# A change to a kernel

A Trainium2 kernel in raw Bass. Each change is traced through the code before it is run; then its result is given, and at the end why.

## The inputs

The reference program's inputs, by name, type and shape:

~~~text
L0_attn_x: float32 [8, 1024, 512]
L0_attn_norm_g: float32 [512]
L0_attn_norm_b: float32 [512]
L0_attn_Wq: float32 [512, 1024]
L0_attn_Wkv: float32 [512, 2048]
L0_attn_q_scale: float32 [64]
L0_attn_k_scale: float32 [64]
L0_attn_null_kv: float32 [16, 4, 64]
L0_attn_Wout: float32 [1024, 512]
L0_ffn_attn_mask: bool [2048, 2048]
L0_ffn_Wg: float32 [512, 16]
L0_ffn_Wq: float32 [16, 512, 64]
L0_ffn_bq: float32 [16, 64]
L0_ffn_Wkv: float32 [16, 512, 128]
L0_ffn_bkv: float32 [16, 128]
L0_ffn_Wo: float32 [16, 64, 512]
L0_ffn_bo: float32 [512]
L0_ffn_ln_g: float32 [512]
L0_ffn_ln_b: float32 [512]
~~~

## The kernel

This version passes the check below. Parts that the changes do not touch are left out, as marked.

~~~python
from contextlib import ExitStack
import numpy as np
import concourse.bass as bass
from concourse import mybir
F32 = mybir.dt.float32
F32R = mybir.dt.float32r
F16 = mybir.dt.float16
BF16 = mybir.dt.bfloat16
I32 = mybir.dt.int32
ALU = mybir.AluOpType
ACT = mybir.ActivationFunctionType
AXX = mybir.AxisListType.X
AXXY = mybir.AxisListType.XY
RMAX = bass.bass_isa.ReduceOp.max
P = 128
NB, N, DIM, H, DH = 8, 1024, 512, 16, 64
NT = N // P
KC = DIM // P
NP = H // 2
NU = NB * NP
NV20 = 20
SL = 48
BL = SL * NP
EPS = 1e-5
XS = 64.0
WS = 1024.0
QA = 1024.0
KA = 1024.0
CS = 1024.0
AS = 2048.0
WC = 388
VS = 16384.0
NEG = -1e30
LOW = -3e38
SLOPES = [2.0 ** (-0.5 * (i + 1)) for i in range(H)]
PIECES = [(qt, c) for qt in range(NT) for c in range(1 + qt // 4)]
STEPS = [(qc, [(kt, 0)]) if kt < 4 * qc + 2 else (qc, [(kt, 0), (kt + 1, 256)]) for qc in range(2) for kt in range(4 * qc + 3)]
NS = len(STEPS)
PL_POOL = (0, 4, 7)
W_PIECE = [45, 46, 48, 57, 64, 66, 70, 74, 77, 82, 84, 91]
W_MAX = [46, 49, 52, 57, 63, 64, 69, 74, 82, 82, 84, 91]
W_SCORE = [91, 94, 100, 105, 108, 114, 118, 122, 126, 132]
W_PLOW = [97, 100, 101, 108, 115, 116, 122, 128, 133, 135]
W_VALUE = [100, 105, 105, 115, 120, 127, 136, 136, 139, 140]
W_ON = [108, 144]
W_OTS = [109, 150]
W_OTL = [111, 151]
W_OTT = [112, 151]
W_OP = [117, 120, 139, 142, 153, 154, 163, 170]
W_ADD = [115, 121, 141, 146, 158, 158, 163, 177]
W_PROJ = [z for z in [-1, 7, 12, 23, 28, 32, 40, 43] for k in range(KC)]
W_KV = [2, 7, 13, 23, 29, 34, 41, 44]
W_VL = [3, 10, 15, 23, 27, 35, 42, 46]
W_STRIP = [29, 42]
W_SQ = [10, 27, 42, 48]
W_SS = [13, 23, 39, 49]
W_POW = [18, 30, 47, 53]
W_TP = [36, 45, 56, 69]
W_HI = [24, 35, 52, 58]
W_LO = [27, 39, 56, 65]
W_ROWS = [50, 94]
W_SHIFT = [69, 91]
W_CTP = [75, 99]
W_NX = [73, 95]
W_NL = [76, 102]
W_NTT = [80, 103]
W_XA = [-98, -94, -90, -86, -82, -78, -74, -70]
W_STAT = [-94, -90, -86, -82, -78, -74, -70, -66]
W_XB = [-60, -49, -37, -36, -23, -13, -11, 8]
W_XF = [-49, -47, -32, -28, -13, 1, 12, 21]
W_XH = [-44, -41, -28, -15, -12, 4, 14, 22]
W_XL = [-36, -36, -26, -8, -5, 9, 29, 34]
W_XTP = [-33, -30, -22, 4, 10, 20, 22, 41]
W_SMALL = [-63, -60, -58, -57, -53]
W_VSC = [-27]
W_BASE = [74, 85, 98, 103, 107, 125, 136, 152]
W_BN = [80, 85, 102, 113, 119, 132, 151, 167]
W_BM = [88, 93, 101, 114, 123, 140, 158, 177]
W_BA = [88, 97, 108, 122, 137, 145, 165, 184]
HOLD = [4.6, 5.2, 7.1]
LATE_ACT = [0, 1, 5, 6, 9, 10, 15, 16, 18, 24, 25, 27, 32, 33, 38, 39]
LATE_DVE = [1, 2, 6, 7, 10, 11, 16, 17, 19, 25, 26, 28, 33, 34, 39, 40]
SLOTS = range(-4, SL * NU + 200)
def due(slot, when, units=NU, period=SL):
    out = []
    for i, off in enumerate(when):
        if (slot - off) % period == 0 and 0 <= (slot - off) // period < units:
            out.append(((slot - off) // period, i))
    return sorted(out)
def due_base(slot, when, first):
    out = [(0, t) for t in range(NT) if SL + 6 * t + first == slot]
    return out + [(b, t) for b, t in due(slot, when, NB, BL) if b]
def width(m):
    qc, blocks = STEPS[m]
    kt, off = blocks[-1]
    return off + 512 - P * max(kt - 4 * qc, 0)
def due_ln(slot, when):
    return [(b, i) for b, i in due(slot, when, NB, BL) if b]
def due_op(slot, when):
    return [(u, t) for u, t in due(slot, when) if u % 2]
def ring_order():
    at, before = {}, {}
    last, read = [None] * 3, [-BL] * 3
    def take(slot, *who):
        i = read.index(min(read))
        at[who], before[who] = i, last[i]
        last[i], read[i] = who, slot
# ... lines 108 to 114 left out
def fused_block(nc, x, norm_g, norm_b, Wq, Wkv, q_scale, k_scale, null_kv, Wout, ln_g, ln_b, out):
    with ExitStack() as ctx:
        def sb(name, shape, dt):
            return ctx.enter_context(nc.sbuf_tensor(name, shape, dt))
        def mk(name):
            return ctx.enter_context(nc.semaphore(name))
        PS = ctx.enter_context(nc.psum_tensor("PS", [P, 8, 512], F32))
        SB, AV, PJ = PS[:, 0:2, :], PS[:, 2:4, 0:264], PS[:, 4, 0:WC]
        WH = sb("WH", [P, KC, NP, WC], F16)
        WL = sb("WL", [P, KC, NP, WC], F16)
        WO = sb("WO", [P, 2, NP, DIM], F16)
        XT = sb("XT", [P, 8, N], F16)
        AR = sb("AR", [P, 12880], F32)
        KQ = AR[:, 0:4096].bitcast(F16).rearrange("p (s j n) -> p s j n", s=2, j=4)
        V = AR[:, 4096:6736].bitcast(F16).rearrange("p (t j c) -> p t j c", t=NV20, j=2)
        PR = AR[:, 6736:8784].rearrange("p (s h n) -> p s h n", s=2, h=2)
        PH = AR[:, 8784:10320].bitcast(F16).rearrange("p (s h n) -> p s h n", s=3, h=2)
        PL = AR[:, 10320:11856].bitcast(F16).rearrange("p (s h n) -> p s h n", s=3, h=2)
        CT = AR[:, 11856:12880].bitcast(F16).rearrange("p (s n) -> p s n", s=2)
        KH, QH, KL, QL = 0, 1, 2, 3
        ACC = sb("ACC", [P, NT, DIM], F32)
        OTF = sb("OT", [P, 2, N], F32)
        OT = OTF[:, :, :].rearrange("p a n -> p (a n)").bitcast(F16).rearrange("p (u c j n) -> p u c j n", u=2, c=2, j=2)
        OTOK = sb("OTOK", [P, 4, P], F32)
        OTK = sb("OTK", [P, 2, 4, P], F16)
        DS = sb("DS", [P, N], BF16)
        STF = sb("STR", [P, 2 * N], F32)
        ST = STF[:, :].bitcast(BF16).rearrange("p (s h n) -> p s h n", s=2, h=2)
        BQR = sb("BQR", [P, NP, 132], BF16)
        LG = sb("LG", [P, DIM], F32)
        LB = sb("LB", [P, DIM], F32)
        XW = sb("XW", [P, 2, DIM], F32)
        XB = sb("XB", [P, DIM], F32)
        XHL = sb("XHL", [P, 2, 8, P], F16)
        QKB = sb("QKB", [P, 3, 2, 264], F32)
        QKH = QKB[:, :, :, :].rearrange("p i t c -> p (i t c)").bitcast(F16).rearrange("p (i t c) -> p i t c", i=3, t=2)
        SQ2 = sb("SQ", [P, 2, 512], F32)
        SQ = SQ2[:, 0, :]
        CTK = sb("CTK", [P, 2, 4, P], F16)
        AL = sb("AL", [P, 8, P], F16)
        W2R = sb("W2R", [P, DH], F32)
        IDF = sb("IDF", [P, P], F32)
        IDB = sb("IDB", [P, P], BF16)
        TRI = sb("TRI", [P, P], BF16)
        ONB = sb("ONB", [P, P], BF16)
        CB = sb("CB", [P, 4, H], F32)
        NBM = sb("NBM", [P, NT, H, 2], BF16)
        NB3 = sb("NB3", [P, 2, H, 2], F32)
        VNT = sb("VNT", [P, NP, 264], F16)
        PNX = sb("PNX", [P, 2, 256], F16)
        PNT = sb("PNT", [P, 2, 2, P], F16)
        PN = sb("PN", [P, 4, 4], F32)
        NSC = sb("NSC", [P, 2, NT, 4], F32)
        MX = sb("MX", [P, 2, 4, 2, 4], F32)
        MM = sb("MM", [P, 8], F32)
        SS = sb("SS", [P, 2, 8], F32)
        RN = sb("RN", [P, 2, 8], F32)
        CL = sb("CL", [P, 2, NT, 4], F32)
        HALF = sb("HALF", [P, 8], F32)
        TWO = sb("TWO", [P, 8], F32)
        RL = sb("RL", [P, 2, 4], F32)
        BN = sb("BN", [P, 6], F32)
        MV = sb("MV", [P, 2, NT, 2], F32)
        RX = sb("RX", [P, 2, 5, NT], F32)
        VSC = sb("VSC", [P, 2, 2, NT], F32)
        BCB = OTF[:, 1, 0:512].rearrange("p (k c) -> p k c", k=KC)
        QS = OTF[:, 1, 512:640].rearrange("p (a c) -> p a c", a=2)
        ONE = OTF[0:8, 1, 640:768]
        GC = OTF[:, 1, 768:772]
        BC = OTF[:, 1, 772:776]
        AM = OTF[:, 1, 776:792]
        GS = OTF[:, 1, 792:796]
        DG = OTF[0:8, 1, 796:804]
        M8 = OTF[0:8, 1, 804:805]
        MSK = sb("MSK", [P, 16], F32)
        BQN = sb("BQN", [P, 2, NP, 4], F32)
        SLP = sb("SLP", [P, 1], F32)
        SLV = sb("SLV", [P, H], F32)
        SLG = sb("SLG", [P, H], F32)
        SC = sb("SC", [P, 16], F32)
        SIG, ISIG = SC[:, 2:3], SC[:, 3:4]
        ISQ, ISO = SC[:, 10:11], SC[:, 12:13]
# ... lines 197 to 203 left out
        WOS = AR[:, 6736:10832].rearrange("p (j n) -> p j n", j=8)
        WLF = WL[:, :, :, :].rearrange("p a b c -> p (a b c)").bitcast(F32)
        IOI = WLF[:, 5120:5184].bitcast(I32)
        IOF = WLF[:, 5184:5248]
        W2 = SQ[:, 400:464]
        WQT = WLF[:, 0:4096].rearrange("p (j n) -> p j n", j=NP)
        VST = STF[:, :].rearrange("p (j q c) -> p j q c", j=NP, c=64)
        HV = VST.rearrange("p j q c -> p q j c")
        VNF = VNT[:, :, :].rearrange("p j (q c) -> p j q c", c=66)
        NK = SQ[0:32, 0:128]
        NV = SQ[0:32, 128:192]
        NKT = SQ[:, 192:224].rearrange("p (j h n) -> p j h n", j=NP, h=2)
        RNK = SQ[0:32, 224:226]
        WNF = SQ[:, 256:384].rearrange("p (k j c) -> p k j c", k=KC, c=4)
        QM = SQ[:, 384:400].rearrange("p (a k) -> p a k", k=KC)
        BQA = OTOK[:, :, :]
        BQB = XB[:, :].rearrange("p (j c) -> p j c", c=128)
        DI = OTF[:, 0, :].bitcast(I32)
        ALF = OTF[:, 0, :]
        ALR = AL[:, :, :].rearrange("p j k -> p (j k)")
        def wq(j):
            if j < 2:
                return WQ0[:, :, 128 * j:128 * j + 128]
            if j < 6:
                return WQ1[:, :, 128 * j - 256:128 * j - 128]
            return WQ2[:, :, 128 * j - 768:128 * j - 640]
        LATE = [(z, j0, j1, off, k) for z, j0, j1, off in ((WK1, 2, 8, 0), (WV1, 2, 8, 260), (WQ1, 2, 6, 128), (WQ2, 6, 8, 128))
                for k in range(KC)]
        def late(i):
            z, j0, j1, off, k = LATE[i]
            scale = GS[:, k:k + 1] if off == 128 else AM[:, 1:2]
            src = z[:, k, :].rearrange("p (j c) -> p j c", c=128)
            return src, scale, WH[:, k, j0:j1, off:off + 128], WL[:, k, j0:j1, off:off + 128]
        BIAS = [(BQA[:, 0:2, :], BQR[:, 0:2, 0:128]), (BQN[:, 0, :, :], BQR[:, :, 128:132]),
                (BQA[:, 2:4, :], BQR[:, 2:4, 0:128]), (BQB, BQR[:, 4:8, 0:128])]
        s_xin = [mk("s_xin0"), mk("s_xin1")]
        s_wout, s_nv, s_small, s_kn, s_lgb = (mk("s_" + z) for z in ("wout", "nv", "small", "kn", "lgb"))
        s_wq0, s_wq1, s_wq2, s_wk0, s_wk1, s_wv0, s_wv1 = (mk("s_" + z) for z in ("wq0", "wq1", "wq2", "wk0", "wk1", "wv0", "wv1"))
        s_pc, s_dc, s_sc, s_msk, s_bqp, s_slp, s_ala = (mk("s_" + z) for z in ("pc", "dc", "sc", "msk", "bqp", "slp", "ala"))
        s_id, s_io, s_sig, s_slv, s_ald = (mk("s_" + z) for z in ("id", "io", "sig", "slv", "ald"))
        s_nks, s_nkr, s_nk, s_nkt, s_nkc, s_wqt, s_wqe = (mk("s_" + z) for z in ("nks", "nkr", "nk", "nkt", "nkc", "wqt", "wqe"))
        s_wn, s_wnf, s_bcb, s_vz, s_bq, s_bqn, s_bqe = (mk("s_" + z) for z in ("wn", "wnf", "bcb", "vz", "bq", "bqn", "bqe"))
        s_am, s_amt, s_dg, s_amb, s_wact, s_spl, s_tri = (mk("s_" + z) for z in ("am", "amt", "dg", "amb", "wact", "spl", "tri"))
        s_bqr, s_al, s_vsa, s_vn, s_scd, s_won, s_woh = (
            mk("s_" + z) for z in ("bqr", "al", "vsa", "vn", "scd", "won", "woh"))
        s_ready, s_ds = mk("s_ready"), mk("s_ds")
        s_x = [mk("s_x0"), mk("s_x1")]
        s_bx = [mk("s_bx0"), mk("s_bx1")]
        s_stat, s_rx, s_xf, s_xh, s_xl = (mk("s_" + z) for z in ("stat", "rx", "xf", "xh", "xl"))
        s_xt = [mk("s_xt0"), mk("s_xt1")]
        s_ct = [mk("s_ct0"), mk("s_ct1")]
        s_proj, s_kvev, s_vl, s_sq, s_ss, s_rn = (mk("s_" + z) for z in ("proj", "kvev", "vl", "sq", "ss", "rn"))
        s_nsc, s_t1, s_hi, s_lo = (mk("s_" + z) for z in ("nsc", "t1", "hi", "lo"))
        s_kq = [mk(f"s_kq{g}") for g in range(4)]
        s_str, s_s, s_mx, s_m, s_cz, s_c = (mk("s_" + z) for z in ("str", "s", "mx", "m", "cz", "c"))
        s_na, s_nx, s_nh, s_nl = (mk("s_" + z) for z in ("na", "nx", "nh", "nl"))
        s_st, s_p, s_ph, s_pl, s_plp = (mk("s_" + z) for z in ("st", "p", "ph", "pl", "plp"))
# ... lines 261 to 264 left out
        s_base, s_bn, s_wo, s_wop, s_vsc = (mk("s_" + z) for z in ("base", "bn", "wo", "wop", "vsc"))
        s_out = [mk(f"s_out{t}") for t in range(NT)]
        BANK, BEFORE = ring_order()
        def rb(*who):
            return PS[:, 5 + BANK[who], :]
        def bank_free(e, *who):
            if BEFORE[who] is None:
                return
            what, u, i = BEFORE[who]
            if what == "s":
                e.wait_ge(s_mx, 24 * u + i + 1)
            else:
                e.wait_ge(s_add, NT * (u // 2) + i + 1)
        class Once:
            def __init__(self, e):
                self.e = e
                self.met = {}
            def wait_ge(self, sem, value):
                if self.met.get(id(sem), 0) < value:
                    self.met[id(sem)] = value
                    self.e.wait_ge(sem, value)
        def chain(e, sem):
            n = [0]
            def step(ins):
                n[0] += 1
                ins.then_inc(sem, 1)
                e.wait_ge(sem, n[0])
            return step
        def pl_done(e, n):
            if n < 0:
                return
            u, m = divmod(n, NS)
            before = sum(z <= m for z in PL_POOL)
            if m in PL_POOL:
                e.wait_ge(s_plp, len(PL_POOL) * u + before)
            else:
                e.wait_ge(s_pl, (NS - len(PL_POOL)) * u + m + 1 - before)
# ... lines 302 to 327 left out
            def turn_rows(b, t):
                w.wait_ge(s_xl, NT * b + t + 1)
                if b:
                    w.wait_ge(s_proj, (NP * b - 1) * NT + t + 1)
                e.dma_start_transpose(XT[:, :, P * t:P * t + P], XHL[:, t % 2, :, :].rearrange("p j c -> p (j c)")).then_inc(s_xt[t % 2], 16)
# ... lines 333 to 393 left out
        def _(e):
# ... lines 395 to 406 left out
            def ln_hi(b, t):
                i = NT * b + t
                w.wait_ge(s_xf, i + 1)
                if i > 1:
                    w.wait_ge(s_xt[t % 2], 16 * (i // 2))
                e.activation(XHL[:, t % 2, 0:4, :], XW[:, t % 2, :].rearrange("p (k c) -> p k c", k=4), ACT.Copy).then_inc(s_xh, 1)
# ... lines 413 to 416 left out
            e.activation(ALF, ALF, ACT.Copy, scale=ISIG).then_inc(s_ala, 1)
            w.wait_ge(s_ala, 2)
            e.activation(ALR, ALF, ACT.Copy).then_inc(s_ala, 1)
            for j in range(NP):
                w.wait_ge(s_wqt, j + 1)
                e.activation(WQT[:, j, :], PS[:, j % 2, :], ACT.Copy).then_inc(s_wqe, 1)
            w.wait_ge(s_wn, NP)
            e.activation(WNF, PS[:, 2, 0:128].rearrange("p (k j c) -> p k j c", k=KC, c=4), ACT.Copy).then_inc(s_wnf, 1)
            ln_hi(0, 0)
            for t in range(NT):
                if t < NT - 1:
                    ln_hi(0, t + 1)
                if t == 2:
                    w.wait_ge(s_bq, 2)
                    e.activation(BQA, PS[:, 3, :].rearrange("p (j c) -> p j c", c=128), ACT.Copy).then_inc(s_bqe, 1)
                    e.activation(BQB, PS[:, 4, :].rearrange("p (j c) -> p j c", c=128), ACT.Copy).then_inc(s_bqe, 1)
                    w.wait_ge(s_bqn, 1)
                    e.activation(BQN[:, 0, :, :], PS[:, 2, 128:160].rearrange("p (j c) -> p j c", c=4), ACT.Copy).then_inc(s_bqe, 1)
            w.wait_ge(s_sc, 1)
            for k in range(KC):
                e.activation(WH[:, k, 0:2, 128:256], WQ0[:, k, :].rearrange("p (j c) -> p j c", c=128), ACT.Copy,
                             scale=GS[:, k:k + 1]).then_inc(s_wact, 1)
            for k in range(KC):
                e.activation(WH[:, k, :, 256:260], WNF[:, k, :, :], ACT.Copy, scale=GS[:, k:k + 1]).then_inc(s_wact, 1)
            for j in range(2):
                for off, src in ((0, WK0), (260, WV0)):
                    e.activation(WH[:, :, j, off:off + 128], src[:, :, 128 * j:128 * j + 128], ACT.Copy,
                                 scale=AM[:, 1:2]).then_inc(s_wact, 1)
            w.wait_ge(s_ready, 1)
            for s in SLOTS:
                for u, t in due(s, W_KV):
                    b, i = u // NP, NT * u + t
                    g = i // 2
                    w.wait_ge(s_proj, i + 1)
                    w.wait_ge(s_vsc, 4 * (b + 1))
                    if i == 12:
                        w.wait_ge(s_spl, 28)
                    if g > 2:
                        w.wait_ge(s_kq[(g - 3) % 4], 32 * ((g - 3) // 4 + 1))
                        w.wait_ge(s_nsc, g - 2)
                    e.activation(QKB[:, g % 3, t % 2, 0:260], PJ[:, 0:260], ACT.Copy).then_inc(s_kvev, 1)
                    if i >= NV20:
                        w.wait_ge(s_av, NS * ((i - NV20) // NT) + 4 + min((i - NV20) % NT, 6))
                    e.activation(V[:, i % NV20, :, 0:64], PJ[:, 260:388].rearrange("p (j c) -> p j c", j=2),
                                 ACT.Copy, scale=VSC[:, b % 2, 1, t:t + 1]).then_inc(s_kvev, 1)
                for u, g in due(s, W_HI):
                    i = 4 * u + g
                    w.wait_ge(s_t1, 2 * i + 2)
                    e.activation(QKH[:, i % 3, :, 0:256].rearrange("p t (j c) -> p t j c", c=64),
                                 SQ2[:, i % 2, :].rearrange("p (t j c) -> p t j c", t=2, c=64), ACT.Copy).then_inc(s_hi, 1)
                for u, g in due(s, W_SQ):
                    i = 4 * u + g
                    w.wait_ge(s_kvev, 4 * i + 3)
                    if i > 1:
                        w.wait_ge(s_ss, 2 * i - 3)
                        w.wait_ge(s_hi, i - 1)
                        w.wait_ge(s_lo, i - 1)
                    e.activation(SQ2[:, i % 2, :].rearrange("p (t c) -> p t c", t=2), QKB[:, i % 3, :, 0:256], ACT.Square).then_inc(s_sq, 1)
                for u, qc in due(s, W_OTS):
                    i = 2 * u + qc
                    w.wait_ge(s_on, i + 1)
                    if i:
                        old = i - 1
                        w.wait_ge(s_ot[old % 2], 16 * (old // 2 + 1))
                    e.activation(OTK[:, 0, :, :], OTOK[:, :, :], ACT.Copy).then_inc(s_oth, 1)
                for u, m in due(s, W_SCORE):
                    n = NS * u + m
# ... lines 484 to 511 left out
                if s in LATE_ACT:
                    i = LATE_ACT.index(s)
                    src, scale, hi, lo = late(i)
                    e.activation(hi, src, ACT.Copy, scale=scale).then_inc(s_wact, 1)
                if s == 11:
                    w.wait_ge(s_nv, 16 * 24)
                    e.activation(VNF[:, :, :, 0:64], VST[:, :, :, :], ACT.Copy, scale=AM[:, 3:4]).then_inc(s_vsa, 1)
                if s == 17:
                    w.wait_ge(s_scd, 1)
                    e.activation(VST[:, :, :, :], VST[:, :, :, :], ACT.Copy, scale=MSK[:, 13:14]).then_inc(s_vsa, 1)
                for j in range(4):
                    if s == 54 + 2 * j:
                        w.wait_ge(s_wo, 4)
                        e.activation(WO[:, 0, 2 * j:2 * j + 2, :], WOS[:, 2 * j:2 * j + 2, :], ACT.Copy,
                                     scale=AM[:, 2:3]).then_inc(s_woh, 1)
                for b, t in due_base(s, W_BN, 4):
                    i = NT * b + t
                    if b:
                        w.wait_ge(s_bx[i % 2], 16 * ((i - NT) // 2 + 1))
# ... lines 531 to 534 left out
                    e.activation(XB[:, :], ACC[:, t, :], ACT.Identity, bias=RX[:, b % 2, 4, t:t + 1],
                                 scale=RX[:, b % 2, 1, t:t + 1]).then_inc(s_bn, 1)
        @block.gpsimd
        def _(e):
# ... lines 539 to 556 left out
            for h in reversed(range(2)):
                for p in reversed(range(NP)):
# ... lines 559 to 562 left out
                    else:
                        ins.then_inc(s_slp, 1)
            for h in range(H):
                e.memset(SLV[:, h:h + 1], SLOPES[h]).then_inc(s_slv, 1)
# ... lines 567 to 569 left out
            pc(e.memset(IDB[:, :], 0.0))
            pc(e.affine_select(out=IDB[:, :], in_=IDB[:, :], compare_op=ALU.not_equal, fill=1.0, base=0,
                               pattern=[[-1, P]], channel_multiplier=1))
            pc(e.memset(TRI[:, :], 0.0))
            e.affine_select(out=TRI[:, :], in_=TRI[:, :], compare_op=ALU.is_ge, fill=NEG, base=0,
                            pattern=[[-1, P]], channel_multiplier=1).then_inc(s_tri, 1)
            w.wait_ge(s_nks, 1)
            e.tensor_tensor(RNK[:, 1:2], RNK[:, 0:1], HALF[0:32, 0:1], ALU.pow).then_inc(s_nkr, 1)
            def ln_small(b, part):
                R = RX[:, b % 2, :, :]
                mean, var = MV[:, b % 2, :, 0], MV[:, b % 2, :, 1]
                n = 11 * b + (0, 2, 5, 6, 9)[part]
                if part == 0:
                    w.wait_ge(s_stat, 2 * NT * (b + 1))
                    if b > 1:
                        w.wait_ge(s_base, 3 * NT * (b - 1))
                        w.wait_ge(s_vl, NT * NP * (b - 1))
                    e.tensor_scalar(R[:, 0, :], var, EPS, None, ALU.add).then_inc(s_rx, 1)
                    w.wait_ge(s_rx, n + 1)
                    e.tensor_tensor(R[:, 0, :], R[:, 0, :], HALF[:, :], ALU.pow).then_inc(s_rx, 1)
# ... lines 590 to 612 left out
            def ln_vsc(b):
                w.wait_ge(s_rx, 11 * (b + 1))
                if b > 1:
                    w.wait_ge(s_ss, 2 * 4 * NP * (b - 1))
                e.tensor_scalar(VSC[:, b % 2, 0, :], RX[:, b % 2, 3, :], SC[:, 11:12], None, ALU.mult).then_inc(s_vsc, 1)
                w.wait_ge(s_vsc, 4 * b + 1)
                e.tensor_tensor(VSC[:, b % 2, 1, :], VSC[:, b % 2, 0, :], TWO[:, :], ALU.pow).then_inc(s_vsc, 1)
                w.wait_ge(s_vsc, 4 * b + 2)
                e.tensor_scalar(CL[:, b % 2, :, 0:2], VSC[:, b % 2, 1, :].rearrange("p (t a) -> p t a", a=1).to_broadcast([P, NT, 2]),
                                1e-24 / (KA * KA), None, ALU.mult).then_inc(s_vsc, 1)
                w.wait_ge(s_vsc, 4 * b + 3)
                e.tensor_scalar(VSC[:, b % 2, 1, :], VSC[:, b % 2, 0, :], SC[:, 13:14], None, ALU.mult).then_inc(s_vsc, 1)
            def ln_lo(b, t):
                i = NT * b + t
                w.wait_ge(s_xh, i + 1)
                e.tensor_tensor(XHL[:, t % 2, 4:8, :], XW[:, t % 2, :].rearrange("p (k c) -> p k c", k=4), XHL[:, t % 2, 0:4, :],
                                ALU.subtract).then_inc(s_xl, 1)
# ... lines 630 to 641 left out
            DJ = WLF[:, 4096:5120].bitcast(I32)
            pc(e.iota(DJ, pattern=[[1, N]], base=-896, channel_multiplier=-1))
            pc(e.tensor_copy(DS[:, :], DJ))
            e.affine_select(out=DS[:, :], in_=DS[:, :], compare_op=ALU.is_ge, fill=-1e33, base=896,
                            pattern=[[-1, N]], channel_multiplier=1).then_inc(s_ds, 1)
            e.tensor_scalar(SLG[:, :], SLV[:, :], ISIG, None, ALU.mult).then_inc(s_ds, 1)
            for t in range(NT):
                ln_lo(0, t)
            bq = chain(e, s_bqp)
            w.wait_ge(s_bqe, 3)
            w.wait_ge(s_scd, 1)
            for i, (raw, row) in enumerate(BIAS):
                if i == 2:
                    pc(e.tensor_scalar(SC[:, 15:16], SC[:, 14:15], 1e-12 / KA, None, ALU.mult))
                    pc(e.tensor_tensor(SC[:, 15:16], SC[:, 15:16], SC[:, 15:16], ALU.mult))
                    for b in range(2):
                        pc(e.tensor_scalar(CL[:, b, :, 2:4], IDF[:, 0:16].rearrange("p (t c) -> p t c", c=2), 0.0, SC[:, 15:16],
                                           ALU.mult, ALU.add))
                    ln_vsc(0)
                bq(e.tensor_scalar(raw, raw, SC[:, 14:15], None, ALU.mult))
                bq(e.tensor_copy(row, raw))
                for r in (64, 96):
                    bq(e.tensor_tensor(raw[r:P], raw[r:P], row[r:P], ALU.subtract))
                    ins = e.tensor_copy(row[r:P], raw[r:P])
                    if r == 64:
                        bq(ins)
                    else:
                        ins.then_inc(s_bqr, 1)
                        w.wait_ge(s_bqr, i + 1)
            w.wait_ge(s_sig, 1)
            w.wait_ge(s_ready, 1)
            for s in SLOTS:
                for u, m in due(s, W_PLOW):
                    n = NS * u + m
                    wide = width(m)
                    if m in PL_POOL:
# ... lines 678 to 680 left out
                        e.tensor_tensor(PL[:, n % 3, :, 0:wide], PR[:, n % 2, :, 0:wide], PH[:, n % 3, :, 0:wide],
                                        ALU.subtract).then_inc(s_plp, 1)
                for u, qc in due(s, W_OTL):
                    w.wait_ge(s_oth, 2 * u + qc + 1)
# ... lines 685 to 724 left out
                for u, qc in due(s, W_NL):
# ... lines 726 to 729 left out
                    if u:
                        w.wait_ge(s_nt[qc], 16 * u)
                    e.tensor_copy(to[:, :, :, 0:2], of).then_inc(s_nh, 1)
                    e.tensor_copy(to[:, :, :, 4:6], of).then_inc(s_nh, 1)
                    w.wait_ge(s_nh, 2 * i + 2)
                    e.tensor_tensor(to[:, :, :, 2:4], of, to[:, :, :, 0:2], ALU.subtract).then_inc(s_nl, 1)
                for b, t in due_ln(s, W_XL):
                    ln_lo(b, t)
                for b, k in due(s, W_VSC, NB, BL):
                    if b:
                        ln_vsc(b)
                for b, t in due_base(s, W_BM, 6):
                    i = NT * b + t
                    w.wait_ge(s_bn, i + 1)
                    w.wait_ge(s_lgb, 32)
                    e.tensor_tensor(XB[:, :], XB[:, :], LG[:, :], ALU.mult).then_inc(s_base, 1)
                    w.wait_ge(s_base, 3 * i + 1)
                for b, t in due_base(s, W_BA, 8):
                    i = NT * b + t
                    w.wait_ge(s_lgb, 32)
                    e.tensor_tensor(XB[:, :], XB[:, :], LB[:, :], ALU.add).then_inc(s_base, 1)
                    w.wait_ge(s_base, 3 * i + 2)
                    if b == 0:
                        w.wait_ge(s_xf, t + 1)
                    e.tensor_tensor(ACC[:, t, :], ACC[:, t, :], XB[:, :], ALU.add).then_inc(s_base, 1)
                    w.wait_ge(s_base, 3 * i + 3)
                if s == 30:
                    w.wait_ge(s_ala, 3)
                    e.tensor_tensor(ALF, ALF, ALR, ALU.subtract).then_inc(s_ald, 1)
                if s == 46:
                    w.wait_ge(s_ala, 5)
                    e.tensor_tensor(ALR, ALR, ALF, ALU.add).then_inc(s_al, 1)
                for b, part in due_ln(s, W_SMALL):
                    ln_small(b, part)
        @block.vector
        def _(e):
            w = Once(e)
            dc = chain(e, s_dc)
            dc(e.memset(ONB[:, :], 0.0))
            for r in (0, 64, 96):
                dc(e.memset(ONB[r:r + 1, :], 1.0))
            dc(e.memset(ONE, 1.0))
            dc(e.memset(AM[:, 0:8], 0.0))
            dc(e.memset(AM[:, 10:11], 1.0))
# ... lines 774 to 781 left out
            dc(e.tensor_scalar(MSK[:, 6:7], MSK[:, 14:15], 4.0, None, ALU.is_lt))
            e.tensor_scalar(MSK[:, 7:8], MSK[:, 14:15], 4.0, None, ALU.is_equal).then_inc(s_msk, 1)
            w.wait_ge(s_msk, 1)
            dc(e.tensor_tensor(MSK[:, 12:13], MSK[:, 6:7], MSK[:, 7:8], ALU.subtract))
# ... lines 786 to 803 left out
            def ln_xf(b, t):
                w.wait_ge(s_rx, 11 * (b + 1))
                if b:
                    w.wait_ge(s_x[t % 2], 16 * (NT * (b - 1) + 4 + t // 2 + 1))
                elif t > 1:
                    w.wait_ge(s_xl, t - 1)
                e.tensor_scalar(XW[:, t % 2, :], XW[:, t % 2, :] if b else ACC[:, t, :], MV[:, b % 2, t, 0:1], RX[:, b % 2, 2, t:t + 1],
                                ALU.subtract, ALU.mult).then_inc(s_xf, 1)
# ... lines 812 to 904 left out
            for s in SLOTS:
# ... lines 906 to 915 left out
                        e.tensor_tensor_reduce(out=r[:, 0:n], in0=r[:, 0:n], in1=ST[:, u % 2, h, o:o + n], scale=1.0, scalar=LOW,
                                               op0=ALU.add, op1=ALU.max,
                                               accum_out=MX[:, qt // 4, qt % 4, h, c:c + 1]).then_inc(s_mx, 1)
                for u, t in due(s, W_VL):
                    b, i = u // NP, NT * u + t
                    w.wait_ge(s_kvev, 2 * i + 2)
                    w.wait_ge(s_vsc, 4 * (b + 1))
                    e.scalar_tensor_tensor(
                        out=V[:, i % NV20, :, 66:130], in0=PJ[:, 260:388].rearrange("p (j c) -> p j c", j=2),
                        scalar=VSC[:, b % 2, 1, t:t + 1], in1=V[:, i % NV20, :, 0:64], op0=ALU.mult,
                        op1=ALU.subtract).then_inc(s_vl, 1)
                for u, g in due(s, W_LO):
                    i = 4 * u + g
                    w.wait_ge(s_hi, i + 1)
                    e.tensor_tensor(QKH[:, i % 3, :, 256:512], SQ2[:, i % 2, :].rearrange("p (t c) -> p t c", t=2),
                                    QKH[:, i % 3, :, 0:256], ALU.subtract).then_inc(s_lo, 1)
                for u, qc in due(s, W_ON):
                    i = 2 * u + qc
# ... lines 934 to 1034 left out
        def _(e):
# ... lines 1036 to 1039 left out
            def null_columns(j):
                w.wait_ge(s_wqe, j + 1)
                for k in range(KC):
                    c = 32 * k + 4 * j
                    ins = e.matmul(PS[:, 2, c:c + 4], WQT[:, j, P * k:P * k + P], NKT[:, j, :, :].rearrange("p h n -> p (h n)"),
                                   start=True, stop=True)
                ins.then_inc(s_wn, 1)
            def bias(i):
                z = (WQ0, WQ1[:, :, 0:256], WQ1[:, :, 256:512], WQ2)[i]
                c = 256 * (i % 2)
                for k in range(KC):
                    ins = e.matmul(PS[:, 3 + i // 2, c:c + 256], BCB[:, k, :], z[:, k, :], start=k == 0, stop=k == KC - 1)
                if i % 2:
                    ins.then_inc(s_bq, 1)
# ... lines 1054 to 1073 left out
            for k in range(KC):
                ins = e.matmul(PS[:, 2, 128:160], BCB[:, k, :], WNF[:, k, :, :].rearrange("p j c -> p (j c)"), start=k == 0,
                               stop=k == KC - 1)
            ins.then_inc(s_bqn, 1)
            w.wait_ge(s_am, 1)
            w.wait_ge(s_bqe, 3)
            e.transpose(PS[0:8, 2, 192:320], AM[:, 0:8], IDF[:, :]).then_inc(s_amt, 1)
            w.wait_ge(s_dg, 1)
            e.matmul(PS[:, 2, 320:328], ONE, DG, start=True, stop=True).then_inc(s_amb, 1)
            w.wait_ge(s_ready, 1)
            w.wait_ge(s_bqr, 2)
            def proj(u, j):
                b, p = divmod(u, NP)
                t, k = divmod(j, KC)
                i = NT * u + t
                xs = slice(P * t, P * t + P)
                if k == 0:
                    w.wait_ge(s_xt[t % 2], 16 * ((NT * b + t) // 2 + 1))
                    if u == 2:
                        w.wait_ge(s_spl, 28)
                        w.wait_ge(s_bqr, 4)
                    if i:
                        w.wait_ge(s_kvev, 2 * i)
                        w.wait_ge(s_vl, i)
                e.matmul(PJ, XT[:, k, xs], WH[:, k, p, :], start=k == 0, stop=False)
                if k == 0:
                    e.matmul(PJ[:, 128:260], ONB[:, :], BQR[:, p, :], start=False, stop=False, skip_group_check=True)
                e.matmul(PJ, XT[:, k, xs], WL[:, k, p, :], start=False, stop=False)
                ins = e.matmul(PJ, XT[:, 4 + k, xs], WH[:, k, p, :], start=False, stop=k == KC - 1)
                if k == KC - 1:
                    ins.then_inc(s_proj, 1)
            for s in SLOTS:
                for u, m in due(s, W_SCORE):
# ... lines 1107 to 1109 left out
                    for g in range(max(2 * qc + 1, blocks[-1][0] // 2) + 1):
                        w.wait_ge(s_kq[g], 32 * (u + 1))
                    w.wait_ge(s_ct[qc], 16 * (u + 1))
                    w.wait_ge(s_al, 1)
# ... lines 1114 to 1135 left out
                for u, i in due(s, W_PIECE):
# ... lines 1137 to 1140 left out
                    for g in range(qt // 2 + 1):
                        w.wait_ge(s_kq[g], 32 * (u + 1))
                    for h in range(2):
                        hs = slice(64 * h, 64 * h + 64)
                        e.matmul(rb("s", u, 2 * i + h)[:, 0:n], KQ[hs, u % 2, QH, P * qt:P * qt + P],
                                 KQ[hs, u % 2, KH, 512 * c:512 * c + n], start=True, stop=True).then_inc(s_s, 1)
                for u, m in due(s, W_SCORE):
                    qc, blocks = STEPS[m]
                    if blocks[0][0] >= 4 * qc:
                        w.wait_ge(s_tri, 1)
                        for h in range(2):
                            for kt, off in blocks:
                                ins = e.matmul(SB[:, h, off:off + P], TRI[:, :], IDB[:, :], start=False, stop=True,
                                               skip_group_check=True)
                            ins.then_inc(s_st, 1)
                for u, m in due(s, W_VALUE):
                    qc, blocks = STEPS[m]
                    n = NS * u + m
                    w.wait_ge(s_ph, n + 1)
                    pl_done(w, n)
                    w.wait_ge(s_vl, NT * u + blocks[-1][0] + 1)
                    if blocks[0][0] == 0:
                        w.wait_ge(s_on, 2 * u + qc)
                    for kt, off in blocks:
                        rel = max(kt - 4 * qc, 0)
                        for h in range(2):
                            VV = V[:, (NT * u + kt) % NV20, h, :]
# ... lines 1168 to 1196 left out
_INS = ["L0_attn_x", "L0_attn_norm_g", "L0_attn_norm_b", "L0_attn_Wq", "L0_attn_Wkv", "L0_attn_q_scale",
        "L0_attn_k_scale", "L0_attn_null_kv", "L0_attn_Wout", "L0_ffn_ln_g", "L0_ffn_ln_b"]
def kernel(**inputs):
# ... lines 1200 to 1204 left out
    for name in _INS:
        a = np.ascontiguousarray(inputs[name])
        arrays[f"in_{name}"] = a
        args.append(nc.dram_tensor(f"in_{name}", a.shape, _mybir.dt.from_np(a.dtype), kind="ExternalInput").ap())
    o = nc.dram_tensor("out_0", (NB, N, DIM), _mybir.dt.from_np(np.dtype("float32")), kind="ExternalOutput").ap()
# ... lines 1210 to 1213 left out
~~~

## The check

Each version is built for the chip and then run in the instruction-level simulator with its race detector on. The run must end, and the outputs must be finite and agree with the reference within bounds. A version can fail by a data race, a semaphore race, a deadlock, NaN or inf, wrong values, a read of memory that it has not written, or a refusal by the build. The simulator fills memory that was never written with NaN and refuses most reads of bytes that still belong to an earlier tile. The race detector takes semaphore waits and drains, with what follows from them, as order. Queue order serves between TensorE's matmuls and transposes, except in the row-tile case below; on another engine it does not order a compute instruction's write after an earlier compute instruction's read, whatever the distance. It also counts as data races, when nothing orders them, two engines on one PSUM bank and 32-partition quadrant, reads included; two matmuls from different row tiles of one tiling mode into one bank and quadrant; and two Pool instructions in which different Q7 cores both read or both write the same 16 partitions, the cores being counted from each operand's start partition. A wait on an engine's compute instruction covers its earlier compute instructions. Most reads of SBUF or PSUM bytes last written under another tensor's name are refused, padding included.

## Change 1, to the kernel above

~~~diff
--- before.py
+++ after.py
@@ -50,6 +50,7 @@
 W_ADD = [115, 121, 141, 146, 158, 158, 163, 177]
 W_PROJ = [z for z in [-1, 7, 12, 23, 28, 32, 40, 43] for k in range(KC)]
 W_KV = [2, 7, 13, 23, 29, 34, 41, 44]
+W_QB = [2, 7, 13, 23, 29, 34, 41, 44]
 W_VL = [3, 10, 15, 23, 27, 35, 42, 46]
 W_STRIP = [29, 42]
 W_SQ = [10, 27, 42, 48]
@@ -87,9 +88,6 @@
         if (slot - off) % period == 0 and 0 <= (slot - off) // period < units:
             out.append(((slot - off) // period, i))
     return sorted(out)
-def due_base(slot, when, first):
-    out = [(0, t) for t in range(NT) if SL + 6 * t + first == slot]
-    return out + [(b, t) for b, t in due(slot, when, NB, BL) if b]
 def width(m):
     qc, blocks = STEPS[m]
     kt, off = blocks[-1]
@@ -140,7 +138,7 @@
         DS = sb("DS", [P, N], BF16)
         STF = sb("STR", [P, 2 * N], F32)
         ST = STF[:, :].bitcast(BF16).rearrange("p (s h n) -> p s h n", s=2, h=2)
-        BQR = sb("BQR", [P, NP, 132], BF16)
+        BQF = sb("BQF", [P, NP, 132], F32)
         LG = sb("LG", [P, DIM], F32)
         LB = sb("LB", [P, DIM], F32)
         XW = sb("XW", [P, 2, DIM], F32)
@@ -155,8 +153,7 @@
         W2R = sb("W2R", [P, DH], F32)
         IDF = sb("IDF", [P, P], F32)
         IDB = sb("IDB", [P, P], BF16)
-        TRI = sb("TRI", [P, P], BF16)
-        ONB = sb("ONB", [P, P], BF16)
+        TRI = sb("TRI", [P, 2, P], BF16)
         CB = sb("CB", [P, 4, H], F32)
         NBM = sb("NBM", [P, NT, H, 2], BF16)
         NB3 = sb("NB3", [P, 2, H, 2], F32)
@@ -187,7 +184,6 @@
         DG = OTF[0:8, 1, 796:804]
         M8 = OTF[0:8, 1, 804:805]
         MSK = sb("MSK", [P, 16], F32)
-        BQN = sb("BQN", [P, 2, NP, 4], F32)
         SLP = sb("SLP", [P, 1], F32)
         SLV = sb("SLV", [P, H], F32)
         SLG = sb("SLG", [P, H], F32)
@@ -216,8 +212,6 @@
         RNK = SQ[0:32, 224:226]
         WNF = SQ[:, 256:384].rearrange("p (k j c) -> p k j c", k=KC, c=4)
         QM = SQ[:, 384:400].rearrange("p (a k) -> p a k", k=KC)
-        BQA = OTOK[:, :, :]
-        BQB = XB[:, :].rearrange("p (j c) -> p j c", c=128)
         DI = OTF[:, 0, :].bitcast(I32)
         ALF = OTF[:, 0, :]
         ALR = AL[:, :, :].rearrange("p j k -> p (j k)")
@@ -234,25 +228,23 @@
             scale = GS[:, k:k + 1] if off == 128 else AM[:, 1:2]
             src = z[:, k, :].rearrange("p (j c) -> p j c", c=128)
             return src, scale, WH[:, k, j0:j1, off:off + 128], WL[:, k, j0:j1, off:off + 128]
-        BIAS = [(BQA[:, 0:2, :], BQR[:, 0:2, 0:128]), (BQN[:, 0, :, :], BQR[:, :, 128:132]),
-                (BQA[:, 2:4, :], BQR[:, 2:4, 0:128]), (BQB, BQR[:, 4:8, 0:128])]
         s_xin = [mk("s_xin0"), mk("s_xin1")]
         s_wout, s_nv, s_small, s_kn, s_lgb = (mk("s_" + z) for z in ("wout", "nv", "small", "kn", "lgb"))
         s_wq0, s_wq1, s_wq2, s_wk0, s_wk1, s_wv0, s_wv1 = (mk("s_" + z) for z in ("wq0", "wq1", "wq2", "wk0", "wk1", "wv0", "wv1"))
-        s_pc, s_dc, s_sc, s_msk, s_bqp, s_slp, s_ala = (mk("s_" + z) for z in ("pc", "dc", "sc", "msk", "bqp", "slp", "ala"))
+        s_pc, s_dc, s_sc, s_msk, s_bqf, s_slp, s_ala = (mk("s_" + z) for z in ("pc", "dc", "sc", "msk", "bqf", "slp", "ala"))
         s_id, s_io, s_sig, s_slv, s_ald = (mk("s_" + z) for z in ("id", "io", "sig", "slv", "ald"))
         s_nks, s_nkr, s_nk, s_nkt, s_nkc, s_wqt, s_wqe = (mk("s_" + z) for z in ("nks", "nkr", "nk", "nkt", "nkc", "wqt", "wqe"))
         s_wn, s_wnf, s_bcb, s_vz, s_bq, s_bqn, s_bqe = (mk("s_" + z) for z in ("wn", "wnf", "bcb", "vz", "bq", "bqn", "bqe"))
         s_am, s_amt, s_dg, s_amb, s_wact, s_spl, s_tri = (mk("s_" + z) for z in ("am", "amt", "dg", "amb", "wact", "spl", "tri"))
-        s_bqr, s_al, s_vsa, s_vn, s_scd, s_won, s_woh = (
-            mk("s_" + z) for z in ("bqr", "al", "vsa", "vn", "scd", "won", "woh"))
+        s_al, s_vsa, s_vn, s_scd, s_won, s_woh = (
+            mk("s_" + z) for z in ("al", "vsa", "vn", "scd", "won", "woh"))
         s_ready, s_ds = mk("s_ready"), mk("s_ds")
         s_x = [mk("s_x0"), mk("s_x1")]
         s_bx = [mk("s_bx0"), mk("s_bx1")]
         s_stat, s_rx, s_xf, s_xh, s_xl = (mk("s_" + z) for z in ("stat", "rx", "xf", "xh", "xl"))
         s_xt = [mk("s_xt0"), mk("s_xt1")]
         s_ct = [mk("s_ct0"), mk("s_ct1")]
-        s_proj, s_kvev, s_vl, s_sq, s_ss, s_rn = (mk("s_" + z) for z in ("proj", "kvev", "vl", "sq", "ss", "rn"))
+        s_proj, s_kvev, s_qb, s_vl, s_sq, s_ss, s_rn = (mk("s_" + z) for z in ("proj", "kvev", "qb", "vl", "sq", "ss", "rn"))
         s_nsc, s_t1, s_hi, s_lo = (mk("s_" + z) for z in ("nsc", "t1", "hi", "lo"))
         s_kq = [mk(f"s_kq{g}") for g in range(4)]
         s_str, s_s, s_mx, s_m, s_cz, s_c = (mk("s_" + z) for z in ("str", "s", "mx", "m", "cz", "c"))
@@ -428,10 +420,10 @@
                     ln_hi(0, t + 1)
                 if t == 2:
                     w.wait_ge(s_bq, 2)
-                    e.activation(BQA, PS[:, 3, :].rearrange("p (j c) -> p j c", c=128), ACT.Copy).then_inc(s_bqe, 1)
-                    e.activation(BQB, PS[:, 4, :].rearrange("p (j c) -> p j c", c=128), ACT.Copy).then_inc(s_bqe, 1)
+                    e.activation(BQF[:, 0:4, 0:128], PS[:, 3, :].rearrange("p (j c) -> p j c", c=128), ACT.Copy).then_inc(s_bqe, 1)
+                    e.activation(BQF[:, 4:8, 0:128], PS[:, 4, :].rearrange("p (j c) -> p j c", c=128), ACT.Copy).then_inc(s_bqe, 1)
                     w.wait_ge(s_bqn, 1)
-                    e.activation(BQN[:, 0, :, :], PS[:, 2, 128:160].rearrange("p (j c) -> p j c", c=4), ACT.Copy).then_inc(s_bqe, 1)
+                    e.activation(BQF[:, :, 128:132], PS[:, 2, 128:160].rearrange("p (j c) -> p j c", c=4), ACT.Copy).then_inc(s_bqe, 1)
             w.wait_ge(s_sc, 1)
             for k in range(KC):
                 e.activation(WH[:, k, 0:2, 128:256], WQ0[:, k, :].rearrange("p (j c) -> p j c", c=128), ACT.Copy,
@@ -442,6 +434,9 @@
                 for off, src in ((0, WK0), (260, WV0)):
                     e.activation(WH[:, :, j, off:off + 128], src[:, :, 128 * j:128 * j + 128], ACT.Copy,
                                  scale=AM[:, 1:2]).then_inc(s_wact, 1)
+            w.wait_ge(s_scd, 1)
+            w.wait_ge(s_bqe, 3)
+            e.activation(BQF[:, :, :], BQF[:, :, :], ACT.Copy, scale=SC[:, 14:15]).then_inc(s_bqf, 1)
             w.wait_ge(s_ready, 1)
             for s in SLOTS:
                 for u, t in due(s, W_KV):
@@ -454,7 +449,7 @@
                     if g > 2:
                         w.wait_ge(s_kq[(g - 3) % 4], 32 * ((g - 3) // 4 + 1))
                         w.wait_ge(s_nsc, g - 2)
-                    e.activation(QKB[:, g % 3, t % 2, 0:260], PJ[:, 0:260], ACT.Copy).then_inc(s_kvev, 1)
+                    e.activation(QKB[:, g % 3, t % 2, 0:128], PJ[:, 0:128], ACT.Copy).then_inc(s_kvev, 1)
                     if i >= NV20:
                         w.wait_ge(s_av, NS * ((i - NV20) // NT) + 4 + min((i - NV20) % NT, 6))
                     e.activation(V[:, i % NV20, :, 0:64], PJ[:, 260:388].rearrange("p (j c) -> p j c", j=2),
@@ -467,6 +462,7 @@
                 for u, g in due(s, W_SQ):
                     i = 4 * u + g
                     w.wait_ge(s_kvev, 4 * i + 3)
+                    w.wait_ge(s_qb, 2 * i + 2)
                     if i > 1:
                         w.wait_ge(s_ss, 2 * i - 3)
                         w.wait_ge(s_hi, i - 1)
@@ -524,7 +520,7 @@
                         w.wait_ge(s_wo, 4)
                         e.activation(WO[:, 0, 2 * j:2 * j + 2, :], WOS[:, 2 * j:2 * j + 2, :], ACT.Copy,
                                      scale=AM[:, 2:3]).then_inc(s_woh, 1)
-                for b, t in due_base(s, W_BN, 4):
+                for b, t in due(s, W_BN, NB, BL):
                     i = NT * b + t
                     if b:
                         w.wait_ge(s_bx[i % 2], 16 * ((i - NT) // 2 + 1))
@@ -570,8 +566,14 @@
             pc(e.memset(IDB[:, :], 0.0))
             pc(e.affine_select(out=IDB[:, :], in_=IDB[:, :], compare_op=ALU.not_equal, fill=1.0, base=0,
                                pattern=[[-1, P]], channel_multiplier=1))
-            pc(e.memset(TRI[:, :], 0.0))
-            e.affine_select(out=TRI[:, :], in_=TRI[:, :], compare_op=ALU.is_ge, fill=NEG, base=0,
+            pc(e.memset(TRI[:, :, :], 0.0))
+            for a in range(2):
+                pc(e.affine_select(out=TRI[:, a, :], in_=TRI[:, a, :], compare_op=ALU.is_ge, fill=NEG, base=64 * a - 64,
+                                   pattern=[[-1, P]], channel_multiplier=1))
+            pc(e.memset(TRI[0:64, :, :], 0.0))
+            pc(e.affine_select(out=TRI[0:64, 0, :], in_=TRI[0:64, 0, :], compare_op=ALU.is_ge, fill=NEG, base=0,
+                               pattern=[[-1, P]], channel_multiplier=1))
+            e.affine_select(out=TRI[0:64, 1, :], in_=TRI[0:64, 1, :], compare_op=ALU.is_ge, fill=NEG, base=64,
                             pattern=[[-1, P]], channel_multiplier=1).then_inc(s_tri, 1)
             w.wait_ge(s_nks, 1)
             e.tensor_tensor(RNK[:, 1:2], RNK[:, 0:1], HALF[0:32, 0:1], ALU.pow).then_inc(s_nkr, 1)
@@ -647,28 +649,13 @@
             e.tensor_scalar(SLG[:, :], SLV[:, :], ISIG, None, ALU.mult).then_inc(s_ds, 1)
             for t in range(NT):
                 ln_lo(0, t)
-            bq = chain(e, s_bqp)
-            w.wait_ge(s_bqe, 3)
             w.wait_ge(s_scd, 1)
-            for i, (raw, row) in enumerate(BIAS):
-                if i == 2:
-                    pc(e.tensor_scalar(SC[:, 15:16], SC[:, 14:15], 1e-12 / KA, None, ALU.mult))
-                    pc(e.tensor_tensor(SC[:, 15:16], SC[:, 15:16], SC[:, 15:16], ALU.mult))
-                    for b in range(2):
-                        pc(e.tensor_scalar(CL[:, b, :, 2:4], IDF[:, 0:16].rearrange("p (t c) -> p t c", c=2), 0.0, SC[:, 15:16],
-                                           ALU.mult, ALU.add))
-                    ln_vsc(0)
-                bq(e.tensor_scalar(raw, raw, SC[:, 14:15], None, ALU.mult))
-                bq(e.tensor_copy(row, raw))
-                for r in (64, 96):
-                    bq(e.tensor_tensor(raw[r:P], raw[r:P], row[r:P], ALU.subtract))
-                    ins = e.tensor_copy(row[r:P], raw[r:P])
-                    if r == 64:
-                        bq(ins)
-                    else:
-                        ins.then_inc(s_bqr, 1)
-                        w.wait_ge(s_bqr, i + 1)
-            w.wait_ge(s_sig, 1)
+            pc(e.tensor_scalar(SC[:, 15:16], SC[:, 14:15], 1e-12 / KA, None, ALU.mult))
+            pc(e.tensor_tensor(SC[:, 15:16], SC[:, 15:16], SC[:, 15:16], ALU.mult))
+            for b in range(2):
+                pc(e.tensor_scalar(CL[:, b, :, 2:4], IDF[:, 0:16].rearrange("p (t c) -> p t c", c=2), 0.0, SC[:, 15:16],
+                                   ALU.mult, ALU.add))
+            ln_vsc(0)
             w.wait_ge(s_ready, 1)
             for s in SLOTS:
                 for u, m in due(s, W_PLOW):
@@ -738,13 +725,13 @@
                 for b, k in due(s, W_VSC, NB, BL):
                     if b:
                         ln_vsc(b)
-                for b, t in due_base(s, W_BM, 6):
+                for b, t in due(s, W_BM, NB, BL):
                     i = NT * b + t
                     w.wait_ge(s_bn, i + 1)
                     w.wait_ge(s_lgb, 32)
                     e.tensor_tensor(XB[:, :], XB[:, :], LG[:, :], ALU.mult).then_inc(s_base, 1)
                     w.wait_ge(s_base, 3 * i + 1)
-                for b, t in due_base(s, W_BA, 8):
+                for b, t in due(s, W_BA, NB, BL):
                     i = NT * b + t
                     w.wait_ge(s_lgb, 32)
                     e.tensor_tensor(XB[:, :], XB[:, :], LB[:, :], ALU.add).then_inc(s_base, 1)
@@ -765,9 +752,6 @@
         def _(e):
             w = Once(e)
             dc = chain(e, s_dc)
-            dc(e.memset(ONB[:, :], 0.0))
-            for r in (0, 64, 96):
-                dc(e.memset(ONB[r:r + 1, :], 1.0))
             dc(e.memset(ONE, 1.0))
             dc(e.memset(AM[:, 0:8], 0.0))
             dc(e.memset(AM[:, 10:11], 1.0))
@@ -916,6 +900,15 @@
                         e.tensor_tensor_reduce(out=r[:, 0:n], in0=r[:, 0:n], in1=ST[:, u % 2, h, o:o + n], scale=1.0, scalar=LOW,
                                                op0=ALU.add, op1=ALU.max,
                                                accum_out=MX[:, qt // 4, qt % 4, h, c:c + 1]).then_inc(s_mx, 1)
+                for u, t in due(s, W_QB):
+                    i = NT * u + t
+                    g = i // 2
+                    w.wait_ge(s_proj, i + 1)
+                    w.wait_ge(s_bqf, 1)
+                    if g > 2:
+                        w.wait_ge(s_kq[(g - 3) % 4], 32 * ((g - 3) // 4 + 1))
+                        w.wait_ge(s_nsc, g - 2)
+                    e.tensor_tensor(QKB[:, g % 3, t % 2, 128:260], PJ[:, 128:260], BQF[:, u % NP, :], ALU.add).then_inc(s_qb, 1)
                 for u, t in due(s, W_VL):
                     b, i = u // NP, NT * u + t
                     w.wait_ge(s_kvev, 2 * i + 2)
@@ -1081,7 +1074,6 @@
             w.wait_ge(s_dg, 1)
             e.matmul(PS[:, 2, 320:328], ONE, DG, start=True, stop=True).then_inc(s_amb, 1)
             w.wait_ge(s_ready, 1)
-            w.wait_ge(s_bqr, 2)
             def proj(u, j):
                 b, p = divmod(u, NP)
                 t, k = divmod(j, KC)
@@ -1091,13 +1083,11 @@
                     w.wait_ge(s_xt[t % 2], 16 * ((NT * b + t) // 2 + 1))
                     if u == 2:
                         w.wait_ge(s_spl, 28)
-                        w.wait_ge(s_bqr, 4)
                     if i:
                         w.wait_ge(s_kvev, 2 * i)
+                        w.wait_ge(s_qb, i)
                         w.wait_ge(s_vl, i)
                 e.matmul(PJ, XT[:, k, xs], WH[:, k, p, :], start=k == 0, stop=False)
-                if k == 0:
-                    e.matmul(PJ[:, 128:260], ONB[:, :], BQR[:, p, :], start=False, stop=False, skip_group_check=True)
                 e.matmul(PJ, XT[:, k, xs], WL[:, k, p, :], start=False, stop=False)
                 ins = e.matmul(PJ, XT[:, 4 + k, xs], WH[:, k, p, :], start=False, stop=k == KC - 1)
                 if k == KC - 1:
@@ -1148,11 +1138,15 @@
                     qc, blocks = STEPS[m]
                     if blocks[0][0] >= 4 * qc:
                         w.wait_ge(s_tri, 1)
-                        for h in range(2):
-                            for kt, off in blocks:
-                                ins = e.matmul(SB[:, h, off:off + P], TRI[:, :], IDB[:, :], start=False, stop=True,
-                                               skip_group_check=True)
-                            ins.then_inc(s_st, 1)
+                        for kt, off in blocks:
+                            for a in range(2):
+                                for h in range(2):
+                                    hs = slice(64 * h, 64 * h + 64)
+                                    to = slice(off + 64 * a, off + 64 * a + 64)
+                                    ins = e.matmul(SB[:, h, to], TRI[hs, a, :], IDB[hs, hs], start=False, stop=True,
+                                                   skip_group_check=True)
+                                    if a and kt == blocks[-1][0]:
+                                        ins.then_inc(s_st, 1)
                 for u, m in due(s, W_VALUE):
                     qc, blocks = STEPS[m]
                     n = NS * u + m
~~~

### Trace

1. The hunks, in order.
- `W_QB` added, equal to `W_KV`: slots 2, 7, 13, 23, 29, 34, 41, 44.
- `due_base` removed. The BN, BM and BA loops use `due(s, W_…, NB, BL)`, so b = 0 now runs at 80.., 88.., 88.. (XB, ACC, s_bn, s_base).
- BQR (BF16) becomes BQF (F32). ONB and BQN go, TRI becomes `[P, 2, P]`, and views BQA, BQB and list BIAS go.
- Semaphores: s_bqp becomes s_bqf, s_bqr goes, s_qb is new.
- ScalarE: three bias copies go into BQF, then an in-place scaling of BQF; the KV copy narrows to `PJ[:, 0:128]`; the Square waits on s_qb.
- Pool: TRI is built in two halves, and the bias splitting loop goes while CL and `ln_vsc(0)` stay.
- VectorE: ONB memsets go; a new W_QB loop reads `PJ[:, 128:260]` (bank 4) and writes QKB.
- TensorE: the ONB×BQR matmul and the s_bqr waits go, proj waits on s_qb, and the triangle matmuls split by h and a.

2. Base schedule for b = 0. BN t=0 is at slot 80, BM and BA at 88, BN t=1 at 85. XB is one buffer, so if ScalarE at slot 85 must wait for BA at slot 88, could this lock up? The same relative slots, 384·b + 85 and 384·b + 88, already served b = 1..7 with more units in flight. For b = 0 there are only the start-up items besides, and LATE_ACT ends at 39 and the WO scaling at 60. Last trip: BN 167, BM 177, BA 184. Adds into ACC come from odd u, u = 1 first: 48+115 = 163 for t=0 (BA at 88), and 48+177 = 225 for t=7 (BA at 184). Each add's slot is later. `if b == 0: w.wait_ge(s_xf, t + 1)` still protects x in ACC. The guard of XB in BN lies in left-out lines. Nothing printed breaks.

3. Space. BQF is 8·132·4 = 4224 bytes against 2112; TRI grows by 256, ONB and BQN give back 256 each. Growth is 1856 bytes. The printed tensors add up to about 216.7 KB per partition, against 224 KiB = 229376 active. The passing version's printed sum, about 214.9 KB, already exceeded 208 KiB, so a 208 KiB cap is not what this build applies. Lines 197–203 are left out, so the full total is not formed, but no printed line shows an overflow.

4. BQF contents. ScalarE writes columns 0:128 of rows 0:4 and 4:8 and columns 128:132 of all rows, each incrementing s_bqe. Together these cover the tensor. `w.wait_ge(s_bqe, 3)` precedes the in-place scaling by `SC[:, 14:15]`, and s_scd is waited for. Is the value the same as before? Old rows held three BF16 parts at partitions 0, 64 and 96, summed by ones in ONB at those partitions. That is the scaled bias to BF16×3; now it is F32. All 128 partitions of BQF come from `BCB[:, k, :]` as stationary operand, whose fill is left out; its shape has 128 columns per k. Readers wait on s_bqf. The one PSUM input plus one SBUF input is a legal VectorE add.

5. Triangle values. `affine_select` keeps 0 where base + p − i ≥ 0. Partitions 64..127: base 64a − 64, p = 64+c, so NEG where i > 64a + c. Partitions 0..63 are rezeroed, then bases 0 and 64: NEG where i > 64a + c. The matmul with `IDB[hs, hs]` gives output column 64a + c the entry `TRI[64h + c, a, i]`, which is the old mask for key i and query 64a + c, for both h. Each Pool step but the last is chained by pc, and every operand starts at partition 0 or covers all 128, so no core meets another's partitions out of order.

6. Triangle row tiles. h = 0 uses partitions 0:64 and writes bank 0; h = 1 uses 64:128 and writes bank 1. Can two row tiles meet in one bank? Within these lines each bank h has only row tile h. The increments: for the last block and a = 1, h = 0 then h = 1, so two s_st counts per step as before, the first after all h = 0 work. The opening score matmuls and the reader of s_st are left out.

7. W_QB against QKB. The write to `QKB[:, g % 3, t % 2, 128:260]` carries the same reuse waits as the KV copy: s_kq and `s_nsc, g - 2`. The Square reads 0:256 after `w.wait_ge(s_qb, 2 * i + 2)`, where i there counts pairs, so both tokens are in. Proj restarts bank 4 only after `s_kvev 2*i`, `s_qb i` and `s_vl i`. Write-after-read on PJ by TensorE is thus covered.

8. W_QB against the KV copy: both read bank 4, so what orders ScalarE and VectorE there? Take u = 0, t = 0, slot 2, i = 0.
 - ScalarE: `w.wait_ge(s_proj, i + 1)` is s_proj ≥ 1, then `s_vsc` ≥ 4, then `e.activation(QKB[:, g % 3, t % 2, 0:128], PJ[:, 0:128], …)` and the V copy from `PJ[:, 260:388]`, raising s_kvev to 1 and 2.
 - VectorE: `w.wait_ge(s_proj, i + 1)` is s_proj ≥ 1, `w.wait_ge(s_bqf, 1)`, then `e.tensor_tensor(QKB[…128:260], PJ[:, 128:260], …)`.
 s_bqf was raised by ScalarE before its slot loop, so it precedes both KV copies and orders neither of them against the add. VectorE's wait `s_kvev, 2 * i + 2` stands only in W_VL, slot 3, after the add. ScalarE's wait on s_qb stands only in W_SQ, slot 10, after the copies.

9. Could another chain supply the order? The KV copies wait on s_vsc (Pool, from `ln_vsc`), for g > 2 on s_kq and s_nsc of g − 3, and for i >= 20 the V copy also on s_av. None follows from the add of the same i. In the other direction, VectorE's latest kvev wait before the add of i is 2(i−1)+2 = 2i from the previous W_VL: it covers tile i−1 only. Middle trip i = 12, slot 48+29 = 77: ScalarE's extra `s_spl, 28` does not follow from that add either. Last trip i = 511 has the same form. So the two engines' reads of bank 4, all four quadrants, are unordered for i = 0 already.

10. Does it matter that the columns are disjoint and both only read? The Trainium skill's PSUM page states that two engines on one bank and 32-partition quadrant collide, ScalarE read with VectorE read included, and disjoint columns included. The check counts reads too.

11. Remaining places. The removed s_bqr and s_bqp have no printed user left. Dropping `w.wait_ge(s_sig, 1)` before `s_ready` leaves no printed reader uncovered there. s_st, s_qb and s_base counts agree with their waits, so no hang shows.

12. Weighing: the schedule, mask and bias arithmetic hold up as far as printed. The unordered PJ reads by ScalarE's KV copies and VectorE's W_QB add are met at the first projection tile and rest wholly on printed lines. The forecast is a data race on PSUM bank 4.

Verdict before the run: it fails with a data race (chance of passing: 4 in 100).

### Result

The version failed with a data race.

~~~text
PsumBankConflict: PSUM bank conflict (core 0): DVE READ(PS) and the earlier Activation READ(PS) both use PSUM bank 4, partitions 0-31, and nothing orders them: the earlier instruction is Activation instruction #47 and engine DVE is only synchronized with Activation instructions through #45.
Prior Instruction I-2997 : ACT Activation wait:S[s_vsc]>=4 out=[dt.float32@QKB_set:[[1584, 128], [1, 128]]] in=[dt.float32@PS_set+2048:[[4096, 128], [1, 128]], 0, 1, 0] func=ActivationFunctionType.Copy  update:S[s_kvev]++1
Current Instruction I-17714 : DVE TensorTensor wait:S[s_bqf]>=1 out=[dt.float32@QKB_set+128:[[1584, 128], [1, 132]]] in=[dt.float32@PS_set+2176:[[4096, 128], [1, 132]], dt.float32@BQF_set:[[1056, 128], [1, 132]]] op=AluOpType.add  update:S[s_qb]++1
~~~

## Trying a fix

Step 8 found it: I-2997 is the tile 0 copy of `PJ[:, 0:128]`, I-17714 the `W_QB` add on `PJ[:, 128:260]`, both in bank 4. VectorE knows Activation only through #45; #47 is unordered. The add must wait for both tile copies, `s_kvev` at `2 * i + 2`.

~~~diff
--- before.py
+++ after.py
@@ -906,4 +906,5 @@
                     w.wait_ge(s_proj, i + 1)
                     w.wait_ge(s_bqf, 1)
+                    w.wait_ge(s_kvev, 2 * i + 2)
                     if g > 2:
                         w.wait_ge(s_kq[(g - 3) % 4], 32 * ((g - 3) // 4 + 1))
~~~

The add now follows both ScalarE reads of its tile, and `proj` already waits for `s_qb`, so the next tile's copies follow the add. The copies stand first in the same ScalarE slot and never wait for their own add; for i >= 20 their `s_av` steps lie in earlier slots, so a deadlock looks unlikely. No space or count changes. Left-out users of QKB and the dropped `s_sig` wait remain the risk. Chance of passing: 77 in 100.

The patched version passed the check.

The run confirms that the wait orders the reported pair and that no deadlock follows; the patched version was not run on a chip. The patch cures the fault, giving up only the overlap of the two engines on bank 4. For t other than 4 and 6, "The add must wait" is too strong: ScalarE's copies could instead wait for `s_qb` of `i + 1`. For t = 4 the patch's wait adds nothing, since W_VL at offset 27 precedes W_QB at 29. The opposite order would deadlock there: VectorE would wait in W_VL for copies that wait for its own later add.

## Why change 1 failed

A shared wait on the producing matmul orders neither reader against the other. Before the change, VectorE's only printed read of PJ stood behind `w.wait_ge(s_kvev, 2 * i + 2)` in the W_VL loop. A chip could give wrong data where the reads overlap in time: the Trainium skill's PSUM page measures ScalarE-read against VectorE-read on one bank and quadrant, disjoint columns included, as PSUM_COLLISION with mostly wrong data.

The trace in hindsight. The forecast was right. Steps 8 and 10 decided it. Step 9 is false for t = 4, its own example i = 12 included: W_VL takes that tile at offset 27 and W_QB at 29 (slots 75 and 77 for i = 12), so VectorE's wait for s_kvev of 2i + 2 comes before that add and orders it after both copies. For t other than 4 and 6, i = 0 included, the step holds. Recounted: BQF and TRI growth 1856 bytes, printed tensors 214876 bytes before it, i = 12 at slot 77, last BA at 184. Steps 8 and 9 rest partly on left-out VectorE and Pool lines when they say no other wait orders the pair; the message settles that for the reported pair. Steps 2, 4 and 6 rest on left-out lines for XB's guard, the fill of BCB and the reader of s_st. The patched version keeps those parts, so the check found no fault in them.

To carry over. When two engines access one PSUM bank in the same 32-partition quadrant, reads included, check that a wait or a chain of waits puts one access after the other: a shared wait on the producing matmul gives no order between two readers, even for disjoint columns.
